# A change to a kernel

A Trainium2 kernel in raw Bass. Each change is traced through the code before it is run; then its result is given, and at the end why.

## The inputs

From the reference program:

~~~python
kernel_name = 'mk_gnn_resnorm_d4_gnn_r8_0a070f'
~~~

The reference program's inputs, by name, type and shape:

~~~text
x: float32 [1024, 512]
src: int32 [16384]
dst: int32 [16384]
L0_gnn_W: float32 [512, 512]
L0_gnn_b: float32 [512]
L0_gnn_diffusion_weights: float32 [4]
L1_gnn_W: float32 [512, 512]
L1_gnn_b: float32 [512]
L2_gnn_wc: float32 [512, 512]
L2_gnn_wn: float32 [512, 512]
L2_gnn_bias: float32 [512]
L3_gnn_Ws: float32 [8, 512, 64]
L3_gnn_Wb: float32 [8, 64]
L3_gnn_a_w: float32 [8, 128]
L3_gnn_a_b: float32 [8]
~~~

## The kernel

This version passes the check below. Parts that the changes do not touch are left out, as marked.

~~~python
from contextlib import ExitStack
import concourse.bass as bass
from concourse import mybir
from concourse.alu_op_type import AluOpType as ALU
F32 = mybir.dt.float32
F16 = mybir.dt.float16
BF16 = mybir.dt.bfloat16
I32 = mybir.dt.int32
ACT = mybir.ActivationFunctionType
AX = mybir.AxisListType.X
P = 128
N = 1024
D = 512
E = 16384
NT = N // P
KT = D // P
HALF = 512
H = 8
DH = D // H
STEPS = 3
EPS = 1e-5
SLOPE = 0.2
GROUP = 256
NG = E // GROUP
NC = GROUP // P
QC = 4
NQ = E // (QC * P)
WIN0 = 10
KEYS = NT * (NQ - 1 + WIN0)
RING = 5
LOOK = 3
H_FROM = 4
H_TO = 31
ZERO_ACT = 6
CAST_COLS = ((0, 256), (256, 512), (512, 1024))
CT_BANKS = (0, 1, 5)
WINDOW_BANKS = (0, 1, 6, 7)
WSCALE = 64.0
ASCALE = 1.0 / 32
EXACT = 2048.0
YW = 2 * (DH + 1)
OS = 9
VMAX, WXMAX = 3.5, 120.0
UMAX = 19.8
LN16 = 2.772588722239781
CA = 3
HT = NT // 2 - 1
VCOL = 32
ORDER = (6, 7, 3, 4, 2, 5, 0, 1)
OUTER = 4
FAR_QUAD = 4
BASE_IN, LO_IN, HI_IN, REL_IN, F_LO_IN, NEG_IN, PLACE_IN, BAD_IN, F_KEY_IN = range(3, 12)
BIG = 2.0 ** 40
HALVES = H // 4
CZ, AHEAD = 4, 4
DENSE_BANK = (6, 7, 0, 1, 2, 3, 4, 5, 6, 7, 0, 1, 6, 7, 0, 1)
DENSE_BEFORE = {8: 0, 9: 1, 10: 2, 11: 3, 12: 8, 13: 9, 14: 10, 15: 11}
EARLY = 4
LAST_BANKS = ((0, 3), (3, 6), (6, NT))
def window(q):
    return q + WIN0
def build(nc, x, xT, src, dst, W0, b0, dw, W1T, b1, wc, wn, b2, W3, W3T, b3, b3T, aw, ab, out):
    with ExitStack() as ctx:
        def sb(name, shape, dt):
            return ctx.enter_context(nc.sbuf_tensor(name, shape, dt))
        def sem(name):
            return ctx.enter_context(nc.semaphore(name))
        ps = ctx.enter_context(nc.psum_tensor("ps", [P, NT, HALF], F32))
        c32 = sb("c32", [P, NT, N], F32)
        cst = sb("cst", [P, NT, N], F16)
# ... lines 71 to 76 left out
        xT32 = xTs[:].rearrange("p v k n -> p (v k n)").bitcast(F32).rearrange("p (k n) -> p k n", k=KT)
        big = sb("big", [P, 4 * 2 * KT * D + 4 * NT * D], F16)
        WS = 4 * 2 * KT * D
# ... lines 80 to 89 left out
        SLOT = {"W0": 0, "W1": 1, "wc": 2, "wn": 3, "W3": 0}
# ... lines 91 to 99 left out
        OW = OS * (DH + 1)
# ... lines 101 to 176 left out
        u_rows = nc.dram_tensor("u_rows", (H, N), F32).ap()
# ... lines 178 to 192 left out
        T, EX, PR = (tep[:, 2 * i:2 * i + 2, :] for i in range(3))
# ... lines 194 to 196 left out
            def __missing__(self, name):
                self[name] = sem(name)
                return self[name]
        S = Semaphores()
        def settle(pool):
            pool.wait_ge(S["const_ready"], 12)
        def by_chunk(t):
            return t.rearrange("p (c g) -> p g c", c=NC)
        def chunks(t, q):
            return t.rearrange("p g c -> p (g c)")[:, QC * q:QC * q + QC]
        def spread(t, q, n):
            return chunks(t, q).unsqueeze(1).broadcast_to([P, n, QC])
        def lo_by_act(q):
            return q > 1 and q % 3 != 1
        def h_bank(t):
            return 2 + t % 4
        def h_parts(q):
            n = NT * KT
            return range((q - H_FROM) * n // (H_TO - H_FROM), (q + 1 - H_FROM) * n // (H_TO - H_FROM)) if H_FROM <= q < H_TO else ()
        def chunk_of(t):
            return next(i for i, (c0, c1) in enumerate(CAST_COLS) if c0 <= t * P < c1)
        def h_quad(t):
            return min(q for q in range(NQ) if KT * t + KT - 1 in h_parts(q))
        def flag(engine, i):
            return engine.value_load(flags[0:1, i:i + 1], min_val=0, max_val=1) > 0
        def bank16(t):
            return ps[:, t, :].bitcast(F16)
        block = ctx.enter_context(nc.Block())
        @block.sync
        def _(sp):
            sp.dma_start(e_dst, dst.rearrange("(g e) -> g e", e=GROUP)).then_inc(S["edges"], 16)
            sp.dma_start(e_src, src.rearrange("(g e) -> g e", e=GROUP)).then_inc(S["edges"], 16)
            sp.dma_start(first_i[:, 0, :], dst.rearrange("(a g e) -> a g e", a=1, e=GROUP)[:, :, 0],
                         allow_slow_non_contiguous=True).then_inc(S["edges"], 16)
            sp.dma_start(dwb[:], dw.rearrange("(a d) -> a d", a=1).broadcast_to([P, STEPS + 1])).then_inc(S["dw_in"], 16)
            sp.dma_start(xT32, xT.rearrange("(k p) n -> p k n", p=P)).then_inc(S["xT_in"], 16)
            sp.dma_start(w0raw, W0.rearrange("(k p) n -> p k n", p=P)).then_inc(S["w_in0"], 16)
            sp.dma_start(w3t, W3T.rearrange("(k p) n -> p k n", p=P)).then_inc(S["w_in5"], 16)
            sp.dma_start(xcur[:], x.rearrange("(t p) d -> p t d", p=P)).then_inc(S["x_in"], 16)
            sp.dma_start(b0w, b0.rearrange("(a d) -> a d", a=1).broadcast_to([P, D])).then_inc(S["small_in"], 16)
            for i, b in enumerate((b1, b2, b3)):
                sp.dma_start(bb[:, i, :], b.rearrange("(a d) -> a d", a=1).broadcast_to([P, D])).then_inc(S["small_in"], 16)
            sp.dma_start(wbc[:], b3T).then_inc(S["small_in"], 16)
            sp.dma_start(abb[:], ab.rearrange("(a h) -> a h", a=1).broadcast_to([P, H])).then_inc(S["small_in"], 16)
            sp.dma_start(abc[:], ab.rearrange("(h a) -> h a", a=1)).then_inc(S["small_in"], 16)
            sp.wait_ge(S["const_ready"], 5)
            step = VCOL + H + 2
            flat = abT[:].rearrange("p k c -> p (k c)")
            for q in range(2):
                for u in range(2):
                    c0 = VCOL * u + q
                    sp.dma_start(flat[q * DH:(q + 1) * DH, c0:c0 + 3 * step + 1:step],
                                 aw.rearrange("(j q) (u p) -> q u p j", q=2, p=DH)[q, u],
                                 allow_slow_non_contiguous=True).then_inc(S["small_in"], 16)
            sp.wait_ge(S["h_done"], NT)
            for n, w in enumerate((W1T, wc, wn, W3)):
                if n >= 2:
                    sp.wait_ge(S["w_lo"], n - 1)
                sp.dma_start(stage[:, n % 2], w.rearrange("(k p) n -> p k n", p=P)).then_inc(S[f"w_in{n + 1}"], 16)
            sp.wait_ge(S["uT_in"], 1)
            sp.dma_start(u_rows.rearrange("h (t p) -> (h t) p", p=P), uT).then_inc(S["u_kept"], 16)
            sp.wait_ge(S["u_kept"], 16)
            sp.wait_ge(S["wx_done"], NT)
            for h in range(2):
                sp.dma_start(uf[:, h], u_rows[h:h + 1].broadcast_to([P, N])).then_inc(S[f"uf_in{h}"], 16)
            for t in range(NT):
                sp.wait_ge(S["out_odd" if t % 2 else "out_even"], t // 2 + 1)
                sp.dma_start(out.rearrange("(t p) d -> t p d", p=P)[t], xcur[:, t, :]).then_inc(S["out_done"], 16)
            sp.wait_ge(S["out_done"], 16 * NT)
        SMALL = 16 * 11
        @block.gpsimd
        def _(pool):
# ... lines 269 to 274 left out
            pool.memset(id32[:], 0.0).then_inc(S["const_ready"], 1)
            pool.iota(iota_lo[:], [[1, P]], base=0, channel_multiplier=0,
                      allow_small_or_imprecise_dtypes=True).then_inc(S["const_ready"], 1)
            pool.wait_ge(S["const_ready"], 2)
            pool.affine_select(out=id32[:], in_=id32[:], compare_op=ALU.not_equal, fill=1.0, base=0,
                               pattern=[[-1, P]], channel_multiplier=1).then_inc(S["const_ready"], 1)
            pool.wait_ge(S["prep"], F_KEY_IN)
            pool.memset(abT[:], 0.0).then_inc(S["const_ready"], 1)
            pool.memset(one[:], 1.0).then_inc(S["const_ready"], 1)
            pool.tensor_scalar(f_cell, i_hi, float(N), 1.0, ALU.mult, ALU.add).then_inc(S["far_a"], 1)
            pool.tensor_copy(f_far, e_dst).then_inc(S["far_a"], 1)
            pool.wait_ge(S["far_a"], 2)
            pool.tensor_tensor(f_cell, f_cell, f_far, ALU.add).then_inc(S["far_a"], 1)
            pool.wait_ge(S["far_a"], 3)
            pool.tensor_tensor(f_far, f_cell, f_bad, ALU.mult).then_inc(S["far_a"], 1)
            pool.wait_ge(S["far_a"], 4)
            pool.tensor_scalar(f_far, f_far, -1.0, None, ALU.add).then_inc(S["idx_far"], 1)
            pool.memset(id16[:], 0.0).then_inc(S["const_ready"], 1)
            pool.memset(sel[:], 0.0).then_inc(S["const_ready"], 1)
# ... lines 294 to 300 left out
            def split_lo(n, name, raw):
                pool.wait_ge(S["w_hi"], n)
                pool.tensor_tensor(ws[:, SLOT[name], 1], raw, ws[:, SLOT[name], 0], ALU.subtract).then_inc(S["w_lo"], 1)
            def weighted_bias(pos, t):
                pool.wait_ge(S["acc_r"], pos + 1)
                pool.tensor_tensor(acc[:, t, :], acc[:, t, :], b0w, ALU.add).then_inc(S["acc_b"], 1)
            pool.wait_ge(S["small_in"], SMALL)
            pool.tensor_tensor(wba[:], abT[:, :, 0:H], abT[:, :, VCOL:VCOL + H], ALU.add).then_inc(S["wba_a"], 1)
            pool.wait_ge(S["wba_a"], 1)
            pool.tensor_tensor(wba[:], wba[:], wbc[:].unsqueeze(2).broadcast_to([P, KT, H]), ALU.mult).then_inc(S["wba_in"], 1)
            pool.wait_ge(S["wsum_in"], 1)
            pool.tensor_scalar(b0w, b0w, wsum[:], None, ALU.mult).then_inc(S["bias_in"], 1)
            pool.wait_ge(S["win_free"], NG)
            c0, c1 = CAST_COLS[2]
            pool.tensor_copy(cst[:, 3:6, c0:c1], c32[:, 3:6, c0:c1]).then_inc(S["cst_pool"], 1)
            split_lo(1, "W1", stage[:, 0])
            split_lo(2, "wc", stage[:, 1])
            pool.wait_ge(S["bias_in"], 1)
            for pos, t in enumerate(ORDER):
                weighted_bias(pos, t)
            split_lo(3, "wn", stage[:, 0])
            pool.wait_ge(S["acc_b"], NT)
            split_lo(4, "W3", stage[:, 1])
            for layer in range(3):
# ... lines 325 to 346 left out
        def _(act):
            def copy(o, i, scale=1.0, **kw):
                return act.activation(o, i, ACT.Copy, scale=scale, **kw)
            act.wait_ge(S["cols"], 3)
            part = c32[:, 0:ZERO_ACT, :].rearrange("p a n -> p (a n)")
            copy(part, zero[:].broadcast_to([P, ZERO_ACT * N])).then_inc(S["c32z"], 1)
            def split_hi(n, name, raw):
                act.wait_ge(S[f"w_in{n}"], 16)
                copy(raw, raw, WSCALE).then_inc(S["w64"], 1)
                act.wait_ge(S["w64"], n)
                copy(ws[:, SLOT[name], 0], raw).then_inc(S["w_hi"], 1)
            act.wait_ge(S["tr"], 1)
            copy(lo16[:], by_chunk(ps[:, 2, 0:E // P])).then_inc(S["nslo_in"], 1)
            copy(nslo[:], by_chunk(ps[:, 2, 0:E // P]), -1.0).then_inc(S["nslo_in"], 1)
            act.wait_ge(S["nslo_in"], 2)
            act.wait_ge(S["const_ready"], 4)
            mine = [q for q in range(NQ) if lo_by_act(q)]
            def distances(i):
                if i >= 2:
                    act.wait_ge(S["lo_act"], i - 1)
                for c in range(QC):
                    act.activation(square[:, i % 2, c, :], iota_lo[:], ACT.Square,
                                   bias=chunks(nslo[:], mine[i])[:, c:c + 1]).then_inc(S["lo_square"], 1)
            def lo_hots(i):
                q = mine[i]
                act.wait_ge(S["lo_square"], QC * (i + 1))
                if q >= RING:
                    act.wait_ge(S["win_done"], 2 * (q - RING) + 2)
                act.activation(hot_lo[:, q % RING, :], square[:, i % 2].rearrange("p c n -> p (c n)"), ACT.Relu,
                               scale=-1.0, bias=1.0).then_inc(S["lo_act"], 1)
            def h_upper(t):
                act.wait_ge(S["h_done"], t + 1)
                copy(cur[:, 0, 0, t, :], ps[:, h_bank(t), :]).then_inc(S["h_hi"], 1)
                copy(acc[:, t, :], ps[:, h_bank(t), :], dwb[:, 0:1]).then_inc(S["acc0"], 1)
            tiles_up = 0
            act.wait_ge(S["dw_in"], 16)
            distances(0)
            for i, q in enumerate(mine):
# ... lines 385 to 387 left out
                if mine[i - 1] <= FAR_QUAD < q:
                    act.wait_ge(S["tr"], 3)
                    copy(far, by_chunk(ps[:, 5, 0:E // P])).then_inc(S["far_in"], 1)
                if h_quad(tiles_up) + 2 <= q:
                    h_upper(tiles_up)
                    tiles_up += 1
            act.wait_ge(S["w_in5"], 16)
            act.wait_ge(S["lo_act"], len(mine))
            junk = square.rearrange("p r c n -> p (r c n)")
            for k in range(KT):
                if k >= 2:
                    act.wait_ge(S["norm_in"], k - 1)
                act.activation(junk[:, k % 2 * D:k % 2 * D + D], w3t[:, k, :], ACT.Square,
                               accum_out=wm[:, 0, k:k + 1]).then_inc(S["norm_in"], 1)
            for t in range(tiles_up, NT):
                h_upper(t)
            act.wait_ge(S["win_free"], NG)
            for c0, c1 in CAST_COLS[0:2]:
                copy(cst[:, 0:CA, c0:c1], c32[:, 0:CA, c0:c1]).then_inc(S["cst_act"], 1)
            for t in range(NT):
                act.wait_ge(S["ct_done"], t + 1)
                copy(cts[:, t, :], bank16(CT_BANKS[t % 3])).then_inc(S["cts_ready"], 1)
                if t == 0:
                    c0, c1 = CAST_COLS[2]
                    copy(cst[:, 6:NT, c0:c1], c32[:, 6:NT, c0:c1]).then_inc(S["cst_act"], 1)
            act.wait_ge(S["const_ready"], 12)
            act.wait_ge(S["inv_r"], 1)
            for k in range(1, STEPS):
                for n in (2 * k - 1, 2 * k):
                    split_hi(n, ("W1", "wc", "wn", "W3")[n - 1], stage[:, (n - 1) % 2])
                for pos, t in enumerate(ORDER):
                    act.wait_ge(S["step_done"], (k - 1) * NT + pos + 1)
                    copy(cur[:, k % 2, 0, t, :], ps[:, t, :], invdeg[:, t:t + 1]).then_inc(S["step_hi"], 1)
            def norm(layer, t, i):
                n = t + (layer * NT + 1)
                act.wait_ge(S["moments"], n)
                act.activation(std[:, bass.ds(t, 1)], mv[:, i, 1:2], ACT.Sqrt, bias=epsc[:]).then_inc(S["std_ready"], 1)
                act.wait_ge(S["nmr_ready"], n)
                r, b = rstd[:, bass.ds(t, 1)], nmr[:, bass.ds(t, 1)]
                if layer < 3:
                    act.activation(cur[:, 1, 0, t, :], xcur[:, t, :], ACT.Identity, bias=b, scale=r).then_inc(S["x_hi"], 1)
                act.activation(xcur[:, t, :], xcur[:, t, :], ACT.Identity, bias=b, scale=r).then_inc(S["x_ready"], 1)
            def xT_evict(layer, t, i):
                act.wait_ge(S["xT_done"], t + (layer * NT + 1))
                copy(xTs[:, :, :, bass.ds(t * P, P)].rearrange("p v k n -> p (v k) n"),
                     bank16(i).rearrange("p (a n) -> p a n", n=P)).then_inc(S["xT_in2"], 1)
            def z_hi(layer, t, i):
                act.wait_ge(S["z_done"], t + (layer * NT + 1))
                copy(cur[:, 0, 0, t, :], ps[:, 4 + i, :], 1 / WSCALE).then_inc(S["z_hi"], 1)
            def exps(t, i):
                act.wait_ge(S["uvc_done"], t + 1)
                act.wait_ge(S["y_lo"], t + 1)
                for e, f in enumerate((1.0, SLOPE)):
                    act.activation(yf[:, i, :, e, DH], ps[:, 2 + i, VCOL:VCOL + H], ACT.Exp, scale=f / WSCALE,
                                   bias=ln16[:]).then_inc(S["exp_in"], 1)
            def y_upper(t, i):
                act.wait_ge(S["y_ready3"], t + 1)
                copy(yh[:, t, 0], yf[:, i].rearrange("p h e d -> p h (e d)")).then_inc(S["y_hi"], 1)
            act.activation(std[:, 0:1], epsc[:], ACT.Sqrt).then_inc(S["warm"], 1)
            act.wait_ge(S["warm"], 1)
# ... lines 448 to 491 left out
            act.wait_ge(S["uT_done"], 1)
            copy(uT, ps[0:H * NT, 2, 0:P]).then_inc(S["uT_in"], 1)
            y_upper(NT - 1, 1)
            act.wait_ge(S["uc_in"], NT)
# ... lines 496 to 499 left out
                def dense_evict(i):
                    act.wait_ge(S["dense_done"], i + 1)
                    copy(dense[:, i // 2, i % 2 * 4:i % 2 * 4 + 4, :].rearrange("p h d -> p (h d)"),
                         ps[:, DENSE_BANK[i], 0:4 * (DH + 1)]).then_inc(S["dense_act"], 1)
# ... lines 504 to 526 left out
            with act.Else():
                act.wait_ge(S["y_lo"], NT + 2)
                def u_copy(h, q):
                    act.wait_ge(S["u_done"], h + 1)
                    copy(ub[:, q], ps[:, 0:4, :].rearrange("p (v a) n -> p v (a n)", v=2)).then_inc(S["ub_ready"], 1)
                def exps(h, q, j):
                    n = h * NT + j
                    act.wait_ge(S["t_ready"], n + 1)
                    act.wait_ge(S["p_ready"], n + 1)
                    act.activation(EX[:, j % 2, :], T[:, j % 2, :], ACT.Exp,
                                   bias=vc[:, 1, bass.ds(j * H + h, 1)]).then_inc(S["e_ready"], 1)
                def o_evict(h):
                    act.wait_ge(S["p_free"], h * NT + (NT + 2))
                    act.wait_ge(S["back_done"], h + 2)
                    copy(oT, ps[0:DH + 1, 4:6, :].rearrange("p a n -> p (a n)")).then_inc(S["oT_in"], 1)
                u_copy(0, 0)
                with act.Fori(0, H // 2) as hp:
# ... lines 544 to 558 left out
        def _(pe):
            mm = pe.matmul
            def three(bank, lhs, rhs, start=True, stop=True):
                for k in range(KT):
                    for n in range(3):
                        ins = part(bank, lhs, rhs, k, n, start, stop)
                return ins
            def part(bank, lhs, rhs, k, n, start=True, stop=True):
                a, b = ((0, 0), (0, 1), (1, 0))[n]
                return mm(bank, lhs(k)[a], rhs(k)[b], start=start and k == 0 and n == 0,
                          stop=stop and k == KT - 1 and n == 2)
            def cols(buf, t):
                return lambda k: [buf[:, v, k, bass.ds(t * P, P)] for v in range(2)]
            def weight(name):
                return lambda k: [ws[:, SLOT[name], v, k, :] for v in range(2)]
# ... lines 574 to 578 left out
                ins = pe.transpose(ps[:, 2, c * NG:(c + 1) * NG], f_lo[:, c * P:(c + 1) * P], id32[0:NG, 0:NG])
            ins.then_inc(S["tr"], 1)
            pe.wait_ge(S["prep"], F_KEY_IN)
            for c in range(NC):
                ins = pe.transpose(ps[:, 3, c * NG:(c + 1) * NG], f_key[:, c * P:(c + 1) * P], id32[0:NG, 0:NG])
            ins.then_inc(S["tr"], 1)
            def h_part(t, k):
                if k == 0 and t == 2:
                    pe.wait_ge(S["far_in"], 2)
                if k == 0 and t >= 4:
                    pe.wait_ge(S["acc0"], t - 3)
                    pe.wait_ge(S["h_lo"], t - 3)
                bank = ps[:, h_bank(t), :]
                ins = mm(bank, xT32[:, k, t * P:(t + 1) * P], w0raw[:, k, :], start=k == 0, stop=k == KT - 1)
                if k == KT - 1:
                    ins.then_inc(S["h_done"], 1)
            def quad(q):
                n = NT * window(q)
                r = q % RING
# ... lines 598 to 601 left out
                for w in (2 * q, 2 * q + 1):
                    pe.wait_ge(S["key_hot"], w + 1)
                    if w >= len(WINDOW_BANKS):
                        pe.wait_ge(S["win_free"], w - len(WINDOW_BANKS) + 1)
                    for c in (w % 2 * NC, w % 2 * NC + 1):
                        if lo_by_act(q):
# ... lines 608 to 610 left out
                        ins = mm(ps[:, WINDOW_BANKS[w % 4], 0:n], left,
                                 hot_key[:, r, w % 2 * NC * n:(w % 2 + 1) * NC * n].rearrange("p (k c) -> p k c", c=NC)[:, :, c % NC],
                                 start=c % NC == 0, stop=c % NC == NC - 1)
                    ins.then_inc(S["win_done"], 1)
            def far_columns():
                pe.wait_ge(S["idx_far"], 2)
                for c in range(NC):
                    pe.transpose(ps[:, 5, c * NG:(c + 1) * NG], f_far[:, c * P:(c + 1) * P], id32[0:NG, 0:NG])
                pe.transpose(ps[0:1, 4, 0:NG], far_at[0:NG, 0:1], id32[0:NG, 0:NG]).then_inc(S["tr"], 1)
            def attention_columns(ks):
                for k in ks:
                    for j in range(KT):
                        ins = mm(ps[:, 2, k * 64:k * 64 + VCOL + H], w3t[:, j, k * P:(k + 1) * P], abT[:, j, :],
                                 start=j == 0, stop=j == KT - 1)
                return ins
            def attention_bias():
                pe.wait_ge(S["wba_in"], 1)
                pe.wait_ge(S["const_ready"], 6)
                for j in range(KT):
                    mm(ps[0:H, 2, 256:257], wba[:, j, :], one[:], start=j == 0, stop=j == KT - 1)
                for j in range(KT):
                    ins = mm(ps[:, 2, 264:264 + H], one[:].broadcast_to([P, P]), wba[:, j, :],
                             start=j == 0, stop=j == KT - 1)
                return ins
            for q in range(NQ):
                quad(q)
                if q == H_FROM:
                    pe.wait_ge(S["key_in"], 1)
                    pe.wait_ge(S["nslo_in"], 2)
                    pe.wait_ge(S["xT_in"], 16)
                    pe.wait_ge(S["w_in0"], 16)
                if q == FAR_QUAD:
                    far_columns()
                for n in h_parts(q):
                    h_part(n // KT, n % KT)
            pe.wait_ge(S["w_in5"], 16)
            pe.wait_ge(S["small_in"], SMALL)
            pe.wait_ge(S["h_lo"], 5)
            pe.wait_ge(S["acc0"], 5)
# ... lines 650 to 652 left out
            with pe.If(flag(pe, 0)):
                pe.wait_ge(S["win_free"], NG)
                pe.wait_ge(S["far_iota"], NT)
                pe.sem_inc(S["far_free"], 1)
# ... lines 657 to 663 left out
                            ins = mm(ps[:, b, :], oh_lo, oh_far[:, b * HALF:(b + 1) * HALF], start=False, stop=False)
                        ins.then_inc(S["far_free"], 1)
                    for b in range(2):
                        ins = mm(ps[:, b, :], sel[:, H, :], iota_n[0:H, 0:HALF], start=False, stop=True)
                    ins.then_inc(S["far_done"], 1)
                    pe.wait_ge(S["far_added"], a * 2 + 2)
                pe.wait_ge(S["far_cast"], NT)
            pe.wait_ge(S["win_free"], NG)
            def ct_block(t):
                pe.wait_ge(S["cst_act"], chunk_of(t) + 1)
                pe.wait_ge(S["cst_dve"], chunk_of(t) + 1)
                if chunk_of(t) == 2:
                    pe.wait_ge(S["cst_pool"], 1)
                if t >= 3:
                    pe.wait_ge(S["cts_ready"], t - 2)
                for j in range(NT):
                    ins = pe.transpose(bank16(CT_BANKS[t % 3])[:, j * P:(j + 1) * P], cst[:, j, t * P:(t + 1) * P], id16[:])
                ins.then_inc(S["ct_done"], 1)
            ct_block(0)
            ct_block(1)
            pe.wait_ge(S["h_hi"], NT)
            pe.wait_ge(S["acc0"], NT)
            pe.wait_ge(S["h_lo"], NT)
            ct_block(2)
            attention_bias().then_inc(S["wa_done"], 1)
            for j in range(NT):
                pe.wait_ge(S["adj_ready"], j + 1)
                if j + 3 < NT:
                    ct_block(j + 3)
                for t in ORDER[0:OUTER]:
                    for v in range(2):
                        ins = mm(ps[:, t, :], adj[:, j, t * P:(t + 1) * P], cur[:, 0, v, j, :],
                                 start=j == 0 and v == 0, stop=j == NT - 1 and v == 1)
                    if j == NT - 1:
# ... lines 698 to 716 left out
            def transposes(layer, t, i):
                pe.wait_ge(S["x_lo"], t + (layer * NT + 1))
                for v in range(2):
                    for k in range(KT):
                        a = v * KT + k
                        ins = pe.transpose(bank16(i)[:, a * P:(a + 1) * P], cur[:, 1, v, t, k * P:(k + 1) * P], id16[:])
                ins.then_inc(S["xT_done"], 1)
            def step(t, first):
                for n, j in enumerate(ORDER):
                    if first:
                        pe.wait_ge(S["step_lo"], NT + n + 1)
                    for v in range(2):
                        ins = mm(ps[:, t, :], adj[:, j, bass.ds(t * P, P)], cur[:, 0, v, j, :],
                                 start=n == 0 and v == 0, stop=n == NT - 1 and v == 1)
                ins.then_inc(S["step_done"], 1)
# ... lines 732 to 756 left out
            def product(layer, name, bank, done, free, n, t):
                pe.wait_ge(S["xT_in2"], t + (layer * NT + 1))
                pe.wait_ge(S[free], n)
                three(ps[:, bank, :], cols(xTs, t), weight(name)).then_inc(S[done], 1)
# ... lines 761 to 763 left out
                def tile(t, parts, first=False):
                    for c in parts:
                        for j in range(NT):
                            if first:
                                pe.wait_ge(S["z_lo"], layer * NT + j + 3)
                            for v in range(2):
                                ins = mm(ps[:, t, :], c[:, j, bass.ds(t * P, P)], cur[:, 0, v, j, :],
                                         start=c is c16 and j == 0 and v == 0,
                                         stop=c is parts[-1] and j == NT - 1 and v == 1)
                    ins.then_inc(S[done], 1)
                def tiles(parts):
                    tile(0, parts, True)
                    with pe.Fori(1, NT - 1) as t:
                        tile(t, parts)
                    transposes(layer + 1, 0, 0)
                    transposes(layer + 1, 1, 1)
                    tile(NT - 1, parts)
# ... lines 781 to 793 left out
            def products1(t, i):
                product(0, "W1", 4 + i, "z_done", "z_lo", t + 1, t)
# ... lines 796 to 798 left out
            def products2(t, i):
                product(1, "wc", 2 + i, "alpha_done", "alpha_in", t + 1, t)
                product(1, "wn", 4 + i, "z_done", "z_lo", t + (NT + 1), t)
# ... lines 802 to 805 left out
            def products3(t, i):
                product(2, "W3", 4 + i, "wx_done", "wx_in", t + 1, t)
                pe.wait_ge(S["nv_in"], t + 1)
                pe.wait_ge(S["exp_in"], t * 2 + 2)
                three(ps[:, 2 + i, 0:VCOL + H], cols(xTs, t), lambda k: [wa[:, v, k, :] for v in range(2)]).then_inc(S["uvc_done"], 1)
            def scores_rows():
                pe.wait_ge(S["xT_in2"], 3 * NT)
                pe.wait_ge(S["y_ready"], 3 * NT)
                for half in range(2):
                    ins = three(ps[0:VCOL + H, 6 + half, :], lambda k: [wa[:, v, k, :] for v in range(2)],
                                lambda k: [xTs[:, v, k, half * HALF:(half + 1) * HALF] for v in range(2)])
                ins.then_inc(S["uv_done"], 1)
            pe.wait_ge(S["wa_lo"], 1)
            def dense_part(i, j):
                t, half = i // HALVES, i % HALVES
                for v in range(2):
                    ins = mm(ps[:, DENSE_BANK[i], 0:4 * (DH + 1)], cst[:, j, t * P:(t + 1) * P],
                             yh[:, j, v, 4 * half:4 * half + 4, DH + 1:YW],
                             start=j == 0 and v == 0, stop=j == NT - 1 and v == 1)
                if j == NT - 1:
                    ins.then_inc(S["dense_done"], 1)
            def pad(bank):
                mm(ps[:, bank, 2 * YW:3 * YW], sel[:, H, :], sel[:, 0:2, 0:DH + 1], start=True, stop=True)
# ... lines 829 to 847 left out
            with pe.If(flag(pe, 2)):
# ... lines 849 to 851 left out
                for i in range(EARLY, 2 * NT):
                    if i in DENSE_BEFORE:
                        pe.wait_ge(S["dense_act" if i % 2 == 0 else "dense_dve"], DENSE_BEFORE[i] // 2 + 1)
                    for j in range(NT):
                        dense_part(i, j)
# ... lines 857 to 897 left out
                def u_spread(h):
                    for a in range(4):
                        for v in range(2):
                            ins = mm(ps[:, a, :], sel[:, h, :], us[:, v, a // 2, a % 2 * HALF:(a % 2 + 1) * HALF],
                                     start=v == 0, stop=v == 1)
                    ins.then_inc(S["u_done"], 1)
                def back(h):
                    pe.wait_ge(S["oT_in"], h + 1)
                    pe.wait_ge(S["back_free"], h + 1)
                    for t in range(NT):
                        ins = pe.transpose(ps[:, 6 + t // 4, t % 4 * (DH + 1):(t % 4 + 1) * (DH + 1)],
                                           oT[:, t * P:(t + 1) * P], id32[0:DH + 1, 0:DH + 1])
                    ins.then_inc(S["back_done"], 1)
# ... lines 911 to 929 left out
        def _(dve):
# ... lines 931 to 942 left out
            def link(ins):
                links[0] += 1
                ins.then_inc(S["link"], 1)
                dve.wait_ge(S["link"], links[0])
# ... lines 947 to 949 left out
            ts(top[:], row_i[:, 1:2], -1.0, float(N - WIN0), ALU.mult, ALU.add).then_inc(S["prep"], 1)
            dve.memset(c32[:, ZERO_ACT:NT, :], 0.0).then_inc(S["c32z"], 1)
            dve.wait_ge(S["edges"], 48)
            dve.wait_ge(S["prep"], 2)
# ... lines 954 to 982 left out
            def key_hots(q):
                n = NT * window(q)
                if q >= RING:
                    dve.wait_ge(S["win_done"], 2 * (q - RING) + 2)
                for w in range(2):
                    tt(hot_key[:, q % RING, w * NC * n:(w + 1) * NC * n].rearrange("p (k c) -> p k c", c=NC), iota_rep[:, 0:n, 0:NC],
                       spread(key16[:], q, n)[:, :, w * NC:(w + 1) * NC], ALU.is_equal).then_inc(S["key_hot"], 1)
            def lo_hots(q):
                if q >= RING:
                    dve.wait_ge(S["win_done"], 2 * (q - RING) + 2)
                tt(hot_lo[:, q % RING, :].rearrange("p (n c) -> p n c", c=QC), iota_rep[:, 0:P, :],
                   spread(lo16[:], q, P), ALU.is_equal).then_inc(S["lo_dve"], 1)
            def first_columns(g):
                v = dve.value_load(packed[0:1, g:g + 1], min_val=0, max_val=2 ** 30 - 1)
                return [(v if c == 0 else v >> 10 * c) & 1023 for c in range(3)]
            def add_window(w, first):
                m = window(w // 2)
                dve.wait_ge(S["win_done"], w + 1)
                if w:
                    dve.wait_ge(S["win_free"], w)
                cells = c32[:, :, bass.ds(first.with_bounds(min_val=0, max_val=N - m), m)]
                tt(cells, cells, ps[:, WINDOW_BANKS[w % 4], 0:NT * m].rearrange("p (a w) -> p a w", w=m),
                   ALU.add).then_inc(S["win_free"], 1)
            def h_lower(t):
                dve.wait_ge(S["acc0"], t + 1)
                tt(cur[:, 0, 1, t, :], ps[:, h_bank(t), :], cur[:, 0, 0, t, :], ALU.subtract).then_inc(S["h_lo"], 1)
# ... lines 1009 to 1018 left out
            for q in range(NQ):
# ... lines 1020 to 1029 left out
                    tiles_low += 1
                if q == FAR_QUAD + 2:
                    dve.wait_ge(S["tr"], 3)
                    link(dve.tensor_reduce(f_flag[:, 0:1], ps[0:1, 4, 0:NG], AX, ALU.max))
                    dve.tensor_copy(flags[:, 0:1], f_flag[:, 0:1]).then_inc(S["far_in"], 1)
                if q == FAR_QUAD + 4:
                    dve.wait_ge(S["dw_in"], 16)
                    dve.tensor_reduce(wsum[:], dwb[:], AX, ALU.add).then_inc(S["wsum_in"], 1)
            dve.wait_ge(S["win_free"], NG)
            for n, (c0, c1) in enumerate(CAST_COLS):
                part = slice(CA, NT) if n < 2 else slice(0, 3)
                dve.tensor_copy(cst[:, part, c0:c1], c32[:, part, c0:c1]).then_inc(S["cst_dve"], 1)
            for t in range(tiles_low, NT):
                h_lower(t)
            dve.wait_ge(S["far_in"], 2)
            with dve.If(flag(dve, 0)):
                dve.wait_ge(S["cst_dve"], len(CAST_COLS))
                dve.wait_ge(S["cst_act"], len(CAST_COLS) - 1)
                dve.wait_ge(S["cst_pool"], 1)
                for a in range(NT):
                    ts(iota_n[:, a * P:(a + 1) * P], iota_lo[:], float(a * P), None, ALU.add).then_inc(S["far_iota"], 1)
                dve.wait_ge(S["far_iota"], NT)
                cols_s = nslo[:].rearrange("p g c -> p (g c)")
                cols_f = far.rearrange("p g c -> p (g c)")
                CHUNKS = NC * NG
                with dve.Fori(0, NT) as a:
                    with dve.Fori(0, CHUNKS) as e:
                        n = a * CHUNKS + e
                        dve.wait_ge(S["far_free"], n + 1)
                        ts(oh_far, iota_n, cols_f[:, bass.ds(e, 1)], None, ALU.is_equal).then_inc(S["far_hot"], 1)
                        ts(oh_lo, iota_lo[:], cols_s[:, bass.ds(e, 1)], 0.0, ALU.add, ALU.is_equal).then_inc(S["far_hot"], 1)
                    dve.wait_ge(S["far_done"], a + 1)
                    ts(far, far, -float(N), None, ALU.add).then_inc(S["far_added"], 1)
                    tt(c32[:, a, :], c32[:, a, :], ps[:, 0:2, :].rearrange("p a n -> p (a n)"), ALU.add).then_inc(S["far_added"], 1)
                    dve.wait_ge(S["far_added"], a * 2 + 2)
                for j in range(NT):
                    dve.tensor_copy(cst[:, j, :], c32[:, j, :]).then_inc(S["far_cast"], 1)
                dve.wait_ge(S["far_cast"], NT)
            dve.wait_ge(S["const_ready"], 12)
            for t in range(NT):
                dve.wait_ge(S["cts_ready"], t + 1)
                if t == 0:
                    dve.wait_ge(S["cst_dve"], len(CAST_COLS))
                    dve.wait_ge(S["cst_act"], len(CAST_COLS) - 1)
                elif t == 3:
                    dve.wait_ge(S["cst_pool"], 1)
                elif t == 6:
                    dve.wait_ge(S["cst_act"], len(CAST_COLS))
                stt(adj[:, t, :], cst[:, t, :], -1.0, cts[:, t, :], ALU.mult, ALU.is_lt,
                    accum_out=deg[:, t:t + 1]).then_inc(S["adj_sum"], 1)
                dve.wait_ge(S["adj_sum"], t + 1)
                diag = adj[:, t, t * P:(t + 1) * P]
                tt(diag, diag, id16[:], ALU.add).then_inc(S["adj_ready"], 1)
            link(ts(deg[:], deg[:], 1.0, 1.0, ALU.add, ALU.max))
            dve.reciprocal(invdeg[:], deg[:]).then_inc(S["inv_r"], 1)
            dve.wait_ge(S["wa_done"], 1)
            link(ts(abT[:], ps[:, 2, 0:256].rearrange("p (k c) -> p k c", c=64)[:, :, 0:VCOL + H], WSCALE, None, ALU.mult))
            link(dve.tensor_copy(wa[:, 0], abT[:]))
# ... lines 1088 to 1095 left out
            def scales(layer, t, i):
                c = bass.ds(t, 1)
                dve.wait_ge(S["std_ready"], t + (layer * NT + 1))
                dve.reciprocal(rstd[:, c], std[:, c]).then_inc(S["rstd_ready"], 1)
                dve.wait_ge(S["rstd_ready"], t + (layer * NT + 1))
                ts(nmr[:, c], mv[:, i, 0:1], rstd[:, c], -1.0, ALU.mult, ALU.mult).then_inc(S["nmr_ready"], 1)
            def moments(layer, t, i):
                dve.drain()
                dve.bn_stats(st[:, i, :], xcur[:, t, :]).then_inc(S["st_a"], 1)
                dve.drain()
                dve.bn_aggr(mv[:, i, :], st[:, i, :]).then_inc(S["moments"], 1)
            def z_lo(layer, t, i):
                dve.wait_ge(S["z_hi"], t + (layer * NT + 1))
                stt(cur[:, 0, 1, t, :], ps[:, 4 + i, :], 1 / WSCALE, cur[:, 0, 0, t, :],
                    ALU.mult, ALU.subtract).then_inc(S["z_lo"], 1)
            def products_in1(t, i):
                z_lo(0, t, i)
            def products_in2(t, i):
                dve.wait_ge(S["alpha_done"], t + 1)
                dve.wait_ge(S["xb_ready"], t + (NT + 1))
                stt(xcur[:, t, :], ps[:, 2 + i, :], 1 / WSCALE, xcur[:, t, :],
                    ALU.mult, ALU.add).then_inc(S["alpha_in"], 1)
                z_lo(1, t, i)
# ... lines 1119 to 1155 left out
            def total0(t):
                dve.wait_ge(S["step_done"], t + ((STEPS - 1) * NT + 1))
                stt(acc[:, t, :], ps[:, t, :], winv[:, STEPS - 1, bass.ds(t, 1)], acc[:, t, :],
                    ALU.mult, ALU.add).then_inc(S["acc_r"], 1)
                dve.wait_ge(S["acc_r"], t + ((STEPS - 1) * NT + 1))
                stt(xcur[:, t, :], acc[:, t, :], 0.0, xcur[:, t, :], ALU.max, ALU.add).then_inc(S["y_ready"], 1)
# ... lines 1162 to 1172 left out
            with dve.If(flag(dve, 1)):
                dve.wait_ge(S["y_ready"], NT)
                with dve.Fori(0, NT) as t:
                    tt(c_left[:, t, :], c32[:, t, :], cst[:, t, :], ALU.subtract).then_inc(S["left_in"], 1)
                with dve.Fori(0, NT) as t:
                    dve.wait_ge(S["left_done"], t + 1)
                    dve.tensor_copy(ct_left[:, t, :], bank16(7)).then_inc(S["left_t"], 1)
            def total1(t):
                dve.wait_ge(S["gather1_done"], t + 1)
                dve.wait_ge(S["xb_ready"], t + 1)
                tt(xcur[:, t, :], ps[:, t, :], xcur[:, t, :], ALU.add).then_inc(S["y_ready"], 1)
# ... lines 1184 to 1189 left out
            def total2(t):
                dve.wait_ge(S["gather2_done"], t + 1)
                stt(xcur[:, t, :], ps[:, t, :], gsc[:, bass.ds(t, 1)], xcur[:, t, :],
                    ALU.mult, ALU.add).then_inc(S["y_ready"], 1)
            norm_loop(2, total2)
            def wx_evict(t, i):
                dve.wait_ge(S["wx_done"], t + 1)
                stt(wx[:, t, :], ps[:, 4 + i, :], 1 / WSCALE, bb[:, 2, :], ALU.mult, ALU.add).then_inc(S["wx_in"], 1)
                dve.wait_ge(S["exp_in"], t * 2 + 6)
                stt(uc[:, :, bass.ds(t, 1)].rearrange("p h a -> p (h a)"), ps[:, 2 + i, 0:H], 1 / WSCALE, crowb[:],
                    ALU.mult, ALU.add).then_inc(S["uc_in"], 1)
                ts(vb[:, t, :], ps[:, 2 + i, VCOL:VCOL + H], BIG / WSCALE, None, ALU.mult).then_inc(S["nv_in"], 1)
            def y_whole(t, i):
                dve.wait_ge(S["wx_in"], t + 3)
                tt(yf[:, i, :, :, 0:DH], wx[:, t, :].rearrange("p (h d) -> p h d", h=H).unsqueeze(2).broadcast_to([P, H, 2, DH]),
                   yf[:, i, :, :, DH:DH + 1].broadcast_to([P, H, 2, DH]), ALU.mult).then_inc(S["y_ready3"], 1)
            def y_lower(t, i):
                dve.wait_ge(S["y_hi"], t + 1)
                tt(yh[:, t, 1], yf[:, i].rearrange("p h e d -> p h (e d)"), yh[:, t, 0],
                   ALU.subtract).then_inc(S["y_lo"], 1)
# ... lines 1210 to 1236 left out
            with dve.If(flag(dve, 2)):
                def mask(h, j):
                    n = h * NT + j
                    if j == 0 and h >= CZ:
                        dve.wait_ge(S["head_done"], h - CZ + 1)
                    dve.wait_ge(S["above_in"], n + 1)
                    tt(cz[h % CZ][:, j, :], above[:, n % AHEAD, :], cst[:, j, :], ALU.min).then_inc(S["cz_ready"], 1)
                def dense_evict(i):
                    dve.wait_ge(S["dense_done"], i + 1)
                    dve.tensor_copy(dense[:, i // 2, i % 2 * 4:i % 2 * 4 + 4, :].rearrange("p h d -> p (h d)"),
                                    ps[:, DENSE_BANK[i], 0:4 * (DH + 1)]).then_inc(S["dense_dve"], 1)
                def combine(h):
# ... lines 1249 to 1267 left out
                    part = comb[:, q, 0:NT, 0:DH]
                    tt(part, part, rdf[:, q, 0:NT].unsqueeze(2).broadcast_to([P, NT, DH]), ALU.mult).then_inc(S["att_in"], 1)
                    dve.wait_ge(S["att_in"], 2 * h + 1)
                    xs = xcur[:, :, h * DH:(h + 1) * DH]
                    tt(xs, xs, part, ALU.add).then_inc(S["att_in"], 1)
                def last_part(b):
                    h, q = H - 1, (H - 1) % 2
# ... lines 1275 to 1293 left out
                def last_norm(b):
                    t0, t1 = LAST_BANKS[b]
                    dve.wait_ge(S["std8"], b + 1)
                    link(dve.reciprocal(rstd[:, t0:t1], std[:, t0:t1]))
                    link(tt(rstd[:, t0:t1], rstd[:, t0:t1], nan[:, t0:t1], ALU.add))
                    stt(nmr[:, t0:t1], mv8[:, t0:t1, 0], -1.0, rstd[:, t0:t1], ALU.mult, ALU.mult).then_inc(S["scale8"], 1)
                    dve.wait_ge(S["scale8"], b + 1)
                    for t in range(t0 + (t0 + 1) % 2, t1, 2):
                        ts(xcur[:, t, :], xcur[:, t, :], rstd[:, t:t + 1], nmr[:, t:t + 1], ALU.mult, ALU.add).then_inc(S["out_odd"], 1)
# ... lines 1303 to 1331 left out
            with dve.Else():
# ... lines 1333 to 1340 left out
                def glink(ins):
                    glinks[0] += 1
                    ins.then_inc(S["glink"], 1)
                    dve.wait_ge(S["glink"], glinks[0])
# ... lines 1345 to 1350 left out
                with dve.Fori(0, H) as h:
                    dve.wait_ge(S["most_free"], h + 1)
                    dve.memset(most, 0.0).then_inc(S["most_a"], 1)
                    for j in range(NT):
                        dve.wait_ge(S["most_a"], h * (2 * NT + 1) + (2 * j + 1))
                        ts(seen, c32[:, j, :], 1.0, wcol[:, bass.ds(j * H + h, 1)], ALU.min, ALU.mult).then_inc(S["most_a"], 1)
                        dve.wait_ge(S["most_a"], h * (2 * NT + 1) + (2 * j + 2))
                        tt(most, most, seen, ALU.max).then_inc(S["most_a"], 1)
# ... lines 1359 to 1380 left out
                def scores(h, q, j):
                    if j == 0:
                        dve.wait_ge(S["ub_ready"], h + 1)
                    dve.wait_ge(S["e_ready"], h * NT + (j + 1))
                    stt(T[:, j % 2, :], ub[:, q, 0, :], vc[:, 0, bass.ds(j * H + h, 1)], ub[:, q, 1, :],
                        ALU.add, ALU.max).then_inc(S["t_ready"], 1)
                def weights(h, j):
                    n = h * NT + j
                    dve.wait_ge(S["e_ready"], n + 3)
                    dve.wait_ge(S["p_free"], n + 1)
                    stt(PR[:, j % 2, :], EX[:, j % 2, :], 2.0, c32[:, j, :], ALU.min, ALU.mult).then_inc(S["p_ready"], 1)
                def head_out(h):
                    o = ps[:, 6:8, 0:4 * (DH + 1)].rearrange("p a (b d) -> p a b d", b=4)
                    dve.wait_ge(S["back_done"], h + 3)
                    ts(rden[:], o[:, :, :, DH], 1e-37, None, ALU.max).then_inc(S["rd_r"], 1)
                    dve.wait_ge(S["rd_r"], h * 2 + 1)
                    dve.reciprocal(rden[:], rden[:]).then_inc(S["rd_r"], 1)
                    dve.wait_ge(S["rd_r"], h * 2 + 2)
                    tt(att.rearrange("p (a b) d -> p a b d", a=2), o[:, :, :, 0:DH],
                       rden[:].unsqueeze(3).broadcast_to([P, 2, 4, DH]), ALU.mult).then_inc(S["back_free"], 1)
                    dve.wait_ge(S["back_free"], h + 2)
                    xs = xcur[:, :, bass.ds(h * DH, DH)]
                    tt(xs, xs, att, ALU.add).then_inc(S["att_added"], 1)
# ... lines 1404 to 1429 left out
def kernel(**inputs):
# ... lines 1431 to 1445 left out
    aps = {k: nc.dram_tensor(f"in_{k}", v.shape, mybir.dt.from_np(v.dtype), kind="ExternalInput").ap()
           for k, v in laid.items()}
    out = nc.dram_tensor("out", (N, D), F32, kind="ExternalOutput").ap()
# ... lines 1449 to 1452 left out
~~~

## The check

Each version is built for the chip and then run in the instruction-level simulator with its race detector on. The run must end, and the outputs must be finite and agree with the reference within bounds. A version can fail by a data race, a semaphore race, a deadlock, NaN or inf, wrong values, a read of memory that it has not written, or a refusal by the build. The simulator fills memory that was never written with NaN and refuses most reads of bytes that still belong to an earlier tile.

## Change 1, to the kernel above

~~~diff
--- before.py
+++ after.py
@@ -48,7 +48,7 @@
 VCOL = 32
 ORDER = (6, 7, 3, 4, 2, 5, 0, 1)
 OUTER = 4
-FAR_QUAD = 4
+FAR_QUAD = 5
 BASE_IN, LO_IN, HI_IN, REL_IN, F_LO_IN, NEG_IN, PLACE_IN, BAD_IN, F_KEY_IN = range(3, 12)
 BIG = 2.0 ** 40
 HALVES = H // 4
@@ -229,8 +229,10 @@
             sp.dma_start(first_i[:, 0, :], dst.rearrange("(a g e) -> a g e", a=1, e=GROUP)[:, :, 0],
                          allow_slow_non_contiguous=True).then_inc(S["edges"], 16)
             sp.dma_start(dwb[:], dw.rearrange("(a d) -> a d", a=1).broadcast_to([P, STEPS + 1])).then_inc(S["dw_in"], 16)
-            sp.dma_start(xT32, xT.rearrange("(k p) n -> p k n", p=P)).then_inc(S["xT_in"], 16)
             sp.dma_start(w0raw, W0.rearrange("(k p) n -> p k n", p=P)).then_inc(S["w_in0"], 16)
+            for half in range(2):
+                nodes = slice(half * HALF, (half + 1) * HALF)
+                sp.dma_start(xT32[:, :, nodes], xT.rearrange("(k p) n -> p k n", p=P)[:, :, nodes]).then_inc(S["xT_in"], 16)
             sp.dma_start(w3t, W3T.rearrange("(k p) n -> p k n", p=P)).then_inc(S["w_in5"], 16)
             sp.dma_start(xcur[:], x.rearrange("(t p) d -> p t d", p=P)).then_inc(S["x_in"], 16)
             sp.dma_start(b0w, b0.rearrange("(a d) -> a d", a=1).broadcast_to([P, D])).then_inc(S["small_in"], 16)
@@ -281,6 +283,7 @@
             pool.wait_ge(S["prep"], F_KEY_IN)
             pool.memset(abT[:], 0.0).then_inc(S["const_ready"], 1)
             pool.memset(one[:], 1.0).then_inc(S["const_ready"], 1)
+            pool.wait_ge(S["win_done"], 4)
             pool.tensor_scalar(f_cell, i_hi, float(N), 1.0, ALU.mult, ALU.add).then_inc(S["far_a"], 1)
             pool.tensor_copy(f_far, e_dst).then_inc(S["far_a"], 1)
             pool.wait_ge(S["far_a"], 2)
@@ -310,9 +313,6 @@
             pool.tensor_tensor(wba[:], wba[:], wbc[:].unsqueeze(2).broadcast_to([P, KT, H]), ALU.mult).then_inc(S["wba_in"], 1)
             pool.wait_ge(S["wsum_in"], 1)
             pool.tensor_scalar(b0w, b0w, wsum[:], None, ALU.mult).then_inc(S["bias_in"], 1)
-            pool.wait_ge(S["win_free"], NG)
-            c0, c1 = CAST_COLS[2]
-            pool.tensor_copy(cst[:, 3:6, c0:c1], c32[:, 3:6, c0:c1]).then_inc(S["cst_pool"], 1)
             split_lo(1, "W1", stage[:, 0])
             split_lo(2, "wc", stage[:, 1])
             pool.wait_ge(S["bias_in"], 1)
@@ -404,12 +404,13 @@
             act.wait_ge(S["win_free"], NG)
             for c0, c1 in CAST_COLS[0:2]:
                 copy(cst[:, 0:CA, c0:c1], c32[:, 0:CA, c0:c1]).then_inc(S["cst_act"], 1)
+            c0, c1 = CAST_COLS[2]
+            copy(cst[:, 7:NT, c0:c1], c32[:, 7:NT, c0:c1]).then_inc(S["cst_act"], 1)
             for t in range(NT):
                 act.wait_ge(S["ct_done"], t + 1)
                 copy(cts[:, t, :], bank16(CT_BANKS[t % 3])).then_inc(S["cts_ready"], 1)
-                if t == 0:
-                    c0, c1 = CAST_COLS[2]
-                    copy(cst[:, 6:NT, c0:c1], c32[:, 6:NT, c0:c1]).then_inc(S["cst_act"], 1)
+                if t == 1:
+                    copy(cst[:, 5:7, c0:c1], c32[:, 5:7, c0:c1]).then_inc(S["cst_act"], 1)
             act.wait_ge(S["const_ready"], 12)
             act.wait_ge(S["inv_r"], 1)
             for k in range(1, STEPS):
@@ -585,6 +586,8 @@
             def h_part(t, k):
                 if k == 0 and t == 2:
                     pe.wait_ge(S["far_in"], 2)
+                if k == 0 and t == 4:
+                    pe.wait_ge(S["xT_in"], 32)
                 if k == 0 and t >= 4:
                     pe.wait_ge(S["acc0"], t - 3)
                     pe.wait_ge(S["h_lo"], t - 3)
@@ -670,10 +673,8 @@
                 pe.wait_ge(S["far_cast"], NT)
             pe.wait_ge(S["win_free"], NG)
             def ct_block(t):
-                pe.wait_ge(S["cst_act"], chunk_of(t) + 1)
-                pe.wait_ge(S["cst_dve"], chunk_of(t) + 1)
-                if chunk_of(t) == 2:
-                    pe.wait_ge(S["cst_pool"], 1)
+                pe.wait_ge(S["cst_act"], (1, 2, 4)[chunk_of(t)])
+                pe.wait_ge(S["cst_dve"], (1, 2, 4)[chunk_of(t)])
                 if t >= 3:
                     pe.wait_ge(S["cts_ready"], t - 2)
                 for j in range(NT):
@@ -681,11 +682,11 @@
                 ins.then_inc(S["ct_done"], 1)
             ct_block(0)
             ct_block(1)
+            attention_bias().then_inc(S["wa_done"], 1)
             pe.wait_ge(S["h_hi"], NT)
             pe.wait_ge(S["acc0"], NT)
             pe.wait_ge(S["h_lo"], NT)
             ct_block(2)
-            attention_bias().then_inc(S["wa_done"], 1)
             for j in range(NT):
                 pe.wait_ge(S["adj_ready"], j + 1)
                 if j + 3 < NT:
@@ -1036,16 +1037,14 @@
                     dve.wait_ge(S["dw_in"], 16)
                     dve.tensor_reduce(wsum[:], dwb[:], AX, ALU.add).then_inc(S["wsum_in"], 1)
             dve.wait_ge(S["win_free"], NG)
-            for n, (c0, c1) in enumerate(CAST_COLS):
-                part = slice(CA, NT) if n < 2 else slice(0, 3)
-                dve.tensor_copy(cst[:, part, c0:c1], c32[:, part, c0:c1]).then_inc(S["cst_dve"], 1)
+            for c0, c1 in CAST_COLS[0:2]:
+                dve.tensor_copy(cst[:, CA:NT, c0:c1], c32[:, CA:NT, c0:c1]).then_inc(S["cst_dve"], 1)
             for t in range(tiles_low, NT):
                 h_lower(t)
             dve.wait_ge(S["far_in"], 2)
             with dve.If(flag(dve, 0)):
-                dve.wait_ge(S["cst_dve"], len(CAST_COLS))
-                dve.wait_ge(S["cst_act"], len(CAST_COLS) - 1)
-                dve.wait_ge(S["cst_pool"], 1)
+                dve.wait_ge(S["cst_dve"], 2)
+                dve.wait_ge(S["cst_act"], 3)
                 for a in range(NT):
                     ts(iota_n[:, a * P:(a + 1) * P], iota_lo[:], float(a * P), None, ALU.add).then_inc(S["far_iota"], 1)
                 dve.wait_ge(S["far_iota"], NT)
@@ -1066,15 +1065,18 @@
                     dve.tensor_copy(cst[:, j, :], c32[:, j, :]).then_inc(S["far_cast"], 1)
                 dve.wait_ge(S["far_cast"], NT)
             dve.wait_ge(S["const_ready"], 12)
+            c0, c1 = CAST_COLS[2]
+            dve.tensor_copy(cst[:, 0:2, c0:c1], c32[:, 0:2, c0:c1]).then_inc(S["cst_dve"], 1)
             for t in range(NT):
                 dve.wait_ge(S["cts_ready"], t + 1)
                 if t == 0:
-                    dve.wait_ge(S["cst_dve"], len(CAST_COLS))
-                    dve.wait_ge(S["cst_act"], len(CAST_COLS) - 1)
-                elif t == 3:
-                    dve.wait_ge(S["cst_pool"], 1)
-                elif t == 6:
-                    dve.wait_ge(S["cst_act"], len(CAST_COLS))
+                    dve.wait_ge(S["cst_dve"], 3)
+                    dve.wait_ge(S["cst_act"], 2)
+                elif t == 2:
+                    dve.tensor_copy(cst[:, 2:5, c0:c1], c32[:, 2:5, c0:c1]).then_inc(S["cst_dve"], 1)
+                    dve.wait_ge(S["cst_dve"], 4)
+                elif t == 5:
+                    dve.wait_ge(S["cst_act"], 4)
                 stt(adj[:, t, :], cst[:, t, :], -1.0, cts[:, t, :], ALU.mult, ALU.is_lt,
                     accum_out=deg[:, t:t + 1]).then_inc(S["adj_sum"], 1)
                 dve.wait_ge(S["adj_sum"], t + 1)
~~~

### Trace

1. Hunks in order.
- `FAR_QUAD` 4 → 5: moves `far_columns` (banks 4, 5), the ACT `far` copy, and the DVE flag and `wsum` work.
- SP: `w0raw` load moved first; the `xT32` load becomes two DMAs, columns 0:512 and 512:1024, each adding 16 to `xT_in`.
- Pool: new `win_done` ≥ 4 wait before `f_cell`; the `win_free` wait and the cast of `cst[:, 3:6, 512:1024]` removed.
- ACT: casts of `cst` rows 7:8, then rows 5:7 after `cts` copy 1.
- PE: `xT_in` ≥ 32 at t=4; `ct_block` waits (1, 2, 4); `attention_bias` moved ahead of the `h_*` waits and `ct_block(2)`.
- DVE: casts of rows 0:2 and 2:5 of the last column chunk, with new `cst_dve`/`cst_act` counts; `cst_pool` waits dropped.

2. `FAR_QUAD`=5. `mine` begins 2, 3, 5, 6, 8, 9. The ACT test `mine[i - 1] <= FAR_QUAD < q` holds once, at q=6 with predecessor 5. Could ACT wait for `tr` ≥ 3 while PE needs ACT for quad 5? The low hots of quad 5 belong to the loop trip before. DVE waits at q=7, where earlier it waited at 6 for quad 4: the same distance. Windows 10 and 11 need `win_free` ≥ 7 and 8, so quads 0..3 added. The DVE loop lines are partly left out; the printed distance is unchanged.

3. Banks 4 and 5 against h tiles. `h_bank` gives t=2 bank 4, t=3 bank 5. n=8 (t=2, k=0) falls at q=11, since 7*32//27=8. `pe.wait_ge(S["far_in"], 2)` precedes it, and the ACT and DVE reads are at q=6 and q=7. This line closes the bank question.

4. Pool wait `win_done` ≥ 4 means quads 0 and 1 are finished. Does PE need a later Pool result to reach that? The memsets of `abT` and `one` (`const_ready` up to 6) come before the wait, so ACT's wait for 4 and SP's for 5 are met. `idx_far` is needed only after quad 5, when `win_done` is 12. No printed cycle arises.

5. The split load. Both DMAs carry `.then_inc(S["xT_in"], 16)`, and SP issues them back to back with no wait between. The first PE use is at q=4:
`pe.wait_ge(S["xT_in"], 16)`, then `h_part(0, 0)` reading `xT32[:, 0, 0:128]`, which is in the first half. Before the change one DMA supplied all 16, so reaching 16 meant everything had landed. Now up to 32 arrive.

6. Can the 16 come from a mixture? Each half has 128 partitions as its outermost dimension, so it is split over 16 DMA engines, each posting +1 as its own share lands. The Trainium skill's DMA page says completion is not FIFO per issuing engine, and warns that when two DMAs in flight share one semaphore, a wait for the first one's total can pass on the second one's early engine completions. Example: 15 engines finish half 0, one of those finishes half 1 too, and the last engine has not finished half 0. The value is 15+1=16; PE passes while eight partitions of half 0 are not landed.

7. Does another line order the halves? `w_in0` covers `w0raw` only. No SP wait stands between the two halves, and no PE wait for `xT_in` ≥ 32 precedes t=0. The line `if k == 0 and t == 4: pe.wait_ge(S["xT_in"], 32)` demands the full total, so t=4..7 are safe, but n=0..15 run with the wait of 16 only. By comparison, `edges` is waited at 48 for three DMAs and `small_in` at `SMALL`, both full totals, while `w_in1..4` have one semaphore per DMA. The wait of 16 is thus one that different increments can meet. Much time passes before quad 4, so the values may well be right; the missing order remains.

8. Casts, coverage of columns 512:1024: ACT 7:8 (`cst_act` 3), ACT 5:7 (4), DVE 0:2 (`cst_dve` 3), DVE 2:5 (4): rows 0..7 once each. Adjacency t=0 waits 3 and 2; t=2 waits `cst_dve` 4; t=5 waits `cst_act` 4, which covers rows 5..7. `ct_block(4..7)` wait 4 and 4. Counts agree.

9. Could these waits lock? `ct_block(4)` is issued at j=1 after `adj_ready` 2. `cst_dve` 4 needs `cts_ready` 3, hence `ct_block(2)`, already issued. `cst_act` 4 needs `ct_done` 2, likewise. The chain runs. Writes to columns 512:1024 do not meet `ct_block(0..3)`, which read 0:512.

10. The far branch waits `cst_dve` 2 and `cst_act` 3. The fourth ACT cast follows `ct_done` 2, and PE issues those transposes after `far_cast`; the DVE late casts follow the branch on its own queue. If the branch runs, the late casts read the updated `c32`.

11. `attention_bias` early writes bank 2, columns 256 to 271. The last h tile there is t=4; `h_lo` ≥ 5 and `acc0` ≥ 5 precede, and `h_hi` of t=4 comes from the ACT copy ahead of `acc0`. `wba_in` ≥ 1 and `const_ready` ≥ 6 still guard operands. `ct_block(2)`, in bank 5, stays behind the `NT` waits.

12. Removed Pool `win_free` wait: `split_lo(1, ...)` still waits `w_hi` 1, which ACT gives after its own `win_free` ≥ `NG`. Any use of `cst_pool` in left-out lines cannot be judged.

13. Weighing: the casts and moved matmuls close. The one fault found is `xT_in` at 16 with two unordered DMAs adding to it; it is met at quad 4, ahead of the cast changes. The same gap leaves the read of half 0 unordered with its write, but it shows first as a wait that different increments can satisfy. The forecast is a semaphore race reported on `xT_in`.

Verdict before the run: it fails with a semaphore race (chance of passing: 12 in 100).

### Result

The version failed with a semaphore race.

~~~text
SemaphoreRace: PE (I-1555) waits for semaphore $103 xT_in >= 16, which can be met by SP (I-57) (incremented it to 16) and also by SP (I-58) (incremented it to 32): on hardware the wait may pass after either.
~~~

## Trying a fix

Steps 5 to 7 found this fault: PE (I-1555) waits `xT_in` >= 16 at quad 4, and SP's two half loads, I-57 and I-58, both feed it. Each half needs its own semaphore, which keeps the split and the late wait; waiting for 32 at once would not.

~~~diff
--- before.py
+++ after.py
@@ -233,5 +233,5 @@
             for half in range(2):
                 nodes = slice(half * HALF, (half + 1) * HALF)
-                sp.dma_start(xT32[:, :, nodes], xT.rearrange("(k p) n -> p k n", p=P)[:, :, nodes]).then_inc(S["xT_in"], 16)
+                sp.dma_start(xT32[:, :, nodes], xT.rearrange("(k p) n -> p k n", p=P)[:, :, nodes]).then_inc(S[("xT_in", "xT_late")[half]], 16)
             sp.dma_start(w3t, W3T.rearrange("(k p) n -> p k n", p=P)).then_inc(S["w_in5"], 16)
             sp.dma_start(xcur[:], x.rearrange("(t p) d -> p t d", p=P)).then_inc(S["x_in"], 16)
@@ -588,5 +588,5 @@
                     pe.wait_ge(S["far_in"], 2)
                 if k == 0 and t == 4:
-                    pe.wait_ge(S["xT_in"], 32)
+                    pe.wait_ge(S["xT_late"], 16)
                 if k == 0 and t >= 4:
                     pe.wait_ge(S["acc0"], t - 3)
~~~

`xT_in` then gets 16 from half 0 alone and `xT_late` 16 from half 1 alone, so each wait at 16 is a full total, and h tiles 0..3 and 4..7 read only their own half. The risks are one more semaphore, a left-out use of `xT_in` that expects both halves, and a fault in the moved casts or the moved `attention_bias` that this stop hid. The trace found those counts consistent, so a pass is likely. Chance of passing: 84 in 100.

The patched version passed the check.

The run confirms that the message on `xT_in` is gone and that no second fault shows; the patched version was not run on a chip. The patch cures the fault: each wait at 16 is the full total of one load. It gives up neither the split nor the late wait, and costs one semaphore. No run tested the moved casts or the earlier `attention_bias` alone, so neither is proven by itself.

## Why change 1 failed

The deciding rule comes from the DMA page of the Trainium skill: each of up to 16 engines adds 1 when its own share lands, so only a full total shows that the data landed, and two DMAs in flight on one semaphore can mix. Before the change one DMA supplied all 16, and that protected the wait at `H_FROM`. A chip would be exposed too, since by that page PE could read stale partitions; not run.

The trace in hindsight. The forecast was right. Steps 5 to 7 decided it, and they hold.

Step 2's claim that the low hots of quad 5 belong to the trip before rests on left-out ACT loop lines. Step 7's remark that the values may well be right is a guess. Step 12 leaves `cst_pool` in left-out lines open.

The patched version keeps the moved casts, the earlier `attention_bias` and `FAR_QUAD` = 5, so the check accepts them together.

To carry over. When one DMA is split into several on the same semaphore with no wait between them, check each wait on it: a wait for less than the full total does not show which transfer landed, so give each part waited for alone its own semaphore, or make the issuing engine wait for it before the next part.
